# A change to a kernel

A Trainium2 kernel in raw Bass. Each change is traced through the code before it is run; then its result is given, and at the end why.

## The inputs

From the reference program:

~~~python
kernel_name = 'mk_conv_seq_d1_conv_nhwc64_566d78'
_drawn_inputs = setup_inputs
def setup_inputs(seed: int = 0):
    np.random.seed(seed)
    _w = jnp.asarray
    def _rec_inputs():
        import jax
        import jax.numpy as jnp
        _gk = jax.random.key(seed)
        x = 7.22e-05 + 1 * jax.random.normal(jax.random.fold_in(_gk, 1), (8, 128, 128, 64), jnp.float32)
        return x
    x = _rec_inputs()
    def _L0_conv_setup():
        import jax, jax.numpy as jnp
        import numpy as np
        KR = 3
        def _neighborhood(x):
            B, H, W, C = x.shape
            xp = jnp.pad(x, ((0, 0), (1, 1), (1, 1), (0, 0)))
            views = [xp[:, 1 + i:1 + i + H, 1 + j:1 + j + W, :] for i in (-1, 0, 1) for j in (-1, 0, 1)]
            return jnp.stack(views, axis=3)
        def _conv(x, w, b):
            return jax.lax.conv_general_dilated(x, w, window_strides=(1, 1), padding='SAME', dimension_numbers=('NHWC', 'HWIO', 'NHWC')) + b
        key = jax.random.key(seed)
        ks = jax.random.split(key, 10)
        B, H, W, D = (8, 128, 128, 64)
        g = lambda k, shape, fan: jax.random.normal(k, shape, jnp.float32) * np.float32(1.0 / np.sqrt(fan))
        return {'x': jax.random.normal(ks[0], (B, H, W, D), jnp.float32), 'Q_P': g(ks[1], (D, D), D), 'K_P': g(ks[2], (D, D), D), 'V_P': g(ks[3], (D, D), D), 'ff1_kernel': g(ks[4], (3, 3, D, D), 9 * D), 'ff1_bias': jax.random.normal(ks[5], (D,), jnp.float32) * 0.01, 'ff2_kernel': g(ks[6], (3, 3, D, 2 * D), 9 * D), 'ff2_bias': jax.random.normal(ks[7], (2 * D,), jnp.float32) * 0.01, 'ff3_kernel': g(ks[8], (3, 3, 2 * D, D), 9 * 2 * D), 'ff3_bias': jax.random.normal(ks[9], (D,), jnp.float32) * 0.01}
    _L0_conv_all = _L0_conv_setup()
    _L0_conv_in = {k: v for k, v in _L0_conv_all.items() if k in ('Q_P', 'K_P', 'V_P', 'ff1_kernel', 'ff1_bias', 'ff2_kernel', 'ff2_bias', 'ff3_kernel', 'ff3_bias', )}
    del _L0_conv_all
    return {
        "x": x,
        "L0_conv_Q_P": _L0_conv_in["Q_P"],
        "L0_conv_K_P": _L0_conv_in["K_P"],
        "L0_conv_V_P": _L0_conv_in["V_P"],
        "L0_conv_ff1_kernel": _L0_conv_in["ff1_kernel"],
        "L0_conv_ff1_bias": _L0_conv_in["ff1_bias"],
        "L0_conv_ff2_kernel": _L0_conv_in["ff2_kernel"],
        "L0_conv_ff2_bias": _L0_conv_in["ff2_bias"],
        "L0_conv_ff3_kernel": _L0_conv_in["ff3_kernel"],
        "L0_conv_ff3_bias": _L0_conv_in["ff3_bias"],
    }
def setup_inputs(seed=0):
    import zlib
    import numpy as np
    out = dict(_drawn_inputs(seed))
    spreads = {}
    factors = {'L0_conv_ff1_bias': 21.716, 'L0_conv_ff2_bias': 8.0, 'L0_conv_ff3_bias': 8.0}
    for name, (base, spread) in spreads.items():
        noise = np.random.default_rng([zlib.crc32(name.encode()), seed]).standard_normal(out[name].shape)
        drawn = base * np.exp(spread * noise) if base else spread * noise
        out[name] = jnp.asarray(drawn.astype(out[name].dtype))
    for name, factor in factors.items():
        out[name] = (out[name] * factor).astype(out[name].dtype)
    return out
~~~

## The kernel

This version passes the check below. Parts that the changes do not touch are left out, as marked.

~~~python
from contextlib import ExitStack
import concourse.bass as bass
from concourse import mybir
import numpy as np
F32 = mybir.dt.float32
F32R = mybir.dt.float32r
BF16 = mybir.dt.bfloat16
ALU = mybir.AluOpType
ACT = mybir.ActivationFunctionType
AX_X = mybir.AxisListType.X
IMAGES, H, W, C = 8, 128, 128, 64
PAIRS = IMAGES // 2
BAND = 8
BANDS = H // BAND
STEPS = BANDS + 1
ALL_STEPS = PAIRS * STEPS
PATCH = 8
HALO = PATCH + 2
KEYS = HALO * HALO
PATCHES = W // PATCH
GROUP = 4
GROUPS = PATCHES // GROUP
HALF = PATCHES // 2
# ... lines 24 to 31 stand in the diff
FULL = slice(0, 128)
LOWER, UPPER = slice(0, C), slice(C, 128)
STREAMS = (2, 1, 0, 3)
# ... lines 35 to 46 stand in the diff
    return (0, 1) if k == DRAIN else (0, RP)
def pairs3(k):
# ... lines 49 to 53 left out
def build(nc, x_bands, x_keys, qt2, kt, vbd, w1, w2, w3, b1, b2, b3, window, eye, eye16, out):
    with ExitStack() as ctx:
        def sb(name, shape, dt):
            return ctx.enter_context(nc.sbuf_tensor(name, shape, dt))
        def pb(name, shape):
            return ctx.enter_context(nc.psum_tensor(name, shape, F32))
        def sem(name):
            return ctx.enter_context(nc.semaphore(name))
# ... lines 62 to 67 left out
        w2l = sb("w2l", [128, 4, 4, 128], F32R)
# ... lines 69 to 80 left out
        rq = sb("rq", [128, PATCHES, C], F32)
        negmax = sb("negmax", [128, GROUPS, GROUP], F32)
        expsum = sb("expsum", [128, GROUPS, GROUP], F32)
# ... lines 84 to 90 stand in the diff
        m2_sb = sb("m2_sb", [128, 2, RP, 2, WT], F32)
        size = RP * 2 * W
# ... lines 93 to 103 left out
        raws = []
# ... lines 105 to 107 left out
            at += n
        half1 = work[:, at:at + 512].rearrange("c (i s n) -> c i s n", i=2, s=2)
# ... lines 110 to 120 stand in the diff
        w_ready = sem("w_ready")
        zeroed = sem("zeroed")
        pool_zeroed = sem("pool_zeroed")
        qk_done = sem("qk_done")
        qk_ready = sem("qk_ready")
        xc_in = sem("xc_in")
        xk_in = sem("xk_in")
        xr_in = sem("xr_in")
        r_done = [sem(f"r{i}_done") for i in range(2)]
        xs_in = sem("xs_in")
        v_done = sem("v_done")
        r_ready = sem("r_ready")
        scores_done = sem("scores_done")
        max_done = sem("max_done")
        exp_done = sem("exp_done")
        inv_done = sem("inv_done")
        prob_ready = sem("prob_ready")
        turned = sem("turned")
        probt_ready = sem("probt_ready")
        mixed = sem("mixed")
        y_ready = sem("y_ready")
        t_ready = sem("t_ready")
# ... lines 143 to 145 left out
        phase_begun = sem("phase_begun")
        act_read = sem("act_read")
        dve_read = sem("dve_read")
        sum_done = sem("sum_done")
        relu_done = sem("relu_done")
        dt_done = sem("dt_done")
        du_high = sem("du_high")
        du_low = sem("du_low")
        d_done = {CONV1: sem("du_done"), ODD: sem("dodd_done"), EVEN: sem("deven_done")}
        out_ready = sem("out_ready")
        sent = sem("sent")
        t_kept = sem("t_kept")
        u_kept = sem("u_kept")
        v_kept = sem("v_kept")
# ... lines 160 to 177 stand in the diff
            return G * ACT_READS + (which + 1 + ACT_READS - ACT_READS * behind - (1 if G is FINAL else 0))
        def middle_read(G, which, behind=0):
            n = {CONV1: 1, CONV3: 3, ODD: 5, EVEN: 6}[which]
            return G * DVE_READS + (n + DVE_READS - DVE_READS * behind - (2 if G is FINAL else 0))
        def outer_read(G, which, behind=0):
            n = {CONV1: 2, CONV3: 4, ODD: 7, EVEN: 8}[which]
            return G * DVE_READS + (n + DVE_READS - DVE_READS * behind - (2 if G is FINAL else 0))
        def relus(G, which, behind=0):
            return G * RELUS + ({CONV1: 1, ODD: 2, EVEN: 3}[which] - RELUS * behind)
# ... lines 187 to 193 stand in the diff
            wait(stage, 1)
            engine.tensor_tensor(mid[:, 0], half, g1, ALU.add)
# ... lines 196 to 219 left out
        def _(sp):
# ... lines 221 to 225 left out
            def load_xc(b):
                sp.dma_start(xc[:], x_bands[b]).then_inc(xc_in, 16)
            def load_xs(b):
                for rows, image in ((LOWER, UPPER), (UPPER, LOWER)):
                    sp.dma_start(xs[rows], x_bands[b][image, 1:1 + BAND, 1 + W // 2:1 + W]).then_inc(xs_in, 16)
            def load_xk(b):
                sp.dma_start(xk[:], x_keys[b]).then_inc(xk_in, 16)
            def load_xr(b):
                for i in range(2):
                    for odd, rows in ((i, LOWER), (1 - i, UPPER)):
                        sp.dma_start(xr[rows, :, i],
                                     x_bands[b][i * C:i * C + C, 1 + odd:1 + BAND:2, 1:1 + W]).then_inc(xr_in, 16)
            def keep(to, at, par, lo):
                for i, rows, image in ((0, FULL, FULL), (1, LOWER, UPPER), (1, UPPER, LOWER)):
                    sp.dma_start(kept[rows, to, at:at + 2, i],
                                 tf[image, par, lo:lo + 2, i, 1:1 + W]).then_inc(carried, 16)
            def keep_first(to, par):
                keep(to, 2, par, 0)
            def keep_last(to, par):
# ... lines 245 to 266 stand in the diff
                sp.wait_ge(out_ready, G + 1)
                first = (G + p) * RP
                if k == 1:
                    to = slots[:, bass.ds(first - RP, 12)].rearrange("c (n s) i w -> c n s i w", s=6)[:, :, 0:2]
                    sp.dma_start(to, sums[CONV3].rearrange("c (n s) i w -> c n s i w", n=2)).then_inc(sent, 16)
# ... lines 272 to 296 stand in the diff
                    sp.dma_start(t[:, 0:1].bitcast(F32), t[:, RP:RP + 1].bitcast(F32)).then_inc(u_kept, 16)
            schedule(sp, step)
            store(FINAL, PAIRS - 1, LAST)
            sp.wait_ge(sent, 16 * (FINAL + 2))
# ... lines 301 to 315 stand in the diff
                near, far = xc[:, 1:1 + BAND, 1:65], xs[:]
# ... lines 317 to 323 stand in the diff
            banks = [[both[:, n, 0:GROUP * KEYS].rearrange("q (a n) -> q a n", n=KEYS) for n in range(2)]
                     for both in score_banks]
            def masks(half):
                mask = window_sb[:].rearrange("q (o n) -> q o n", o=1).broadcast_to([128, GROUP, KEYS])
                for n, swap in ((0, False), (1, True)):
                    for rows in (LOWER, UPPER):
                        to = (UPPER if rows is LOWER else LOWER) if swap else rows
                        nc.tensor.matmul(banks[half][n][to], eye16_sb[rows, rows], mask[rows], start=True, stop=False)
            def scores(b, half):
                for a in range(GROUP):
                    for n, swap in ((0, False), (1, True)):
                        patch = half * HALF + n * GROUP + a
                        for rows in (LOWER, UPPER):
                            to = (UPPER if rows is LOWER else LOWER) if swap else rows
                            mm = nc.tensor.matmul(banks[half][n][to, a], rq[rows, patch],
                                                  xc[rows, :, patch * PATCH:patch * PATCH + HALO],
# ... lines 340 to 347 stand in the diff
                        last = nc.tensor.transpose(score_banks[half][0:KEYS, n, a * C:(a + 1) * C],
                                                   prob[rows, 2 * half + a // GROUP, a % GROUP], eye_sb[rows, rows])
                        if a == HALF - 1:
                            last.then_inc(turned, 1)
            def mix(b, half):
                if half == 0:
                    pe.wait_ge(xk_in, b * 16 + 16)
                pe.wait_ge(probt_ready, b * 2 + (half + 1))
                for a in range(HALF):
                    patch = half * HALF + a
                    for i, image in enumerate((LOWER, UPPER)):
# ... lines 359 to 366 stand in the diff
                    for i, image in ((1, UPPER), (0, LOWER)):
                        to = UPPER if odd != i else LOWER
                        bank = far_banks[to, i].rearrange("c (a r s) -> c a r s", r=RP, s=PATCH)
                        mm = nc.tensor.matmul(bank, v_sb[image, image], moving[image, :, odd::2], start=True, stop=True)
                        mm.then_inc(v_done, 1)
            def tap1(k, i, m, n, rows, o, s, start, stop):
# ... lines 373 to 375 left out
                bank = conv_banks[:, i if m in (1, 2) else 2 + i]
                mm = nc.tensor.matmul(bank[(LOWER, UPPER)[o], n * 256 + lo * 64:n * 256 + hi * 64],
                                      w1f[i][rows, m, s, o * C:o * C + C], dt[rows, lo + s:hi + s, m, i],
# ... lines 379 to 394 stand in the diff
                for n, m in enumerate((0, 3) if outer else (2, 1)):
                    for i, rows, o in ((0, LOWER, 0), (0, UPPER, 1), (1, UPPER, 0), (1, LOWER, 1)):
# ... lines 397 to 407 stand in the diff
                bank = conv_banks[:, bank_of(CONV3, j)]
                def tap(odd, s, start, stop):
                    rows, source = (LOWER, UPPER)[odd], (dodd, deven)[s % 2]
# ... lines 411 to 428 left out
            def tap2(k, which, j, rows, s, w, d, start, stop):
                lo, hi = pairs2(k)
                spans = [(lo, hi)]
                if k == 0 and (which, rows) == (EVEN, LOWER) and s == 0:
                    spans = [(0, 1), (2, RP)]
# ... lines 434 to 444 stand in the diff
                    pe.wait_ge(du_high, G * 2 + 1)
# ... lines 446 to 459 stand in the diff
                pe.wait_ge(du_low, G * 2 + (j // 2 + 1))
                for s in range(2):
# ... lines 462 to 474 left out
            pe.wait_ge(const_in, 16 * 9)
            nc.tensor.matmul(near_banks[:, 0, 0:C], qt_sb[:], kt_sb[:], start=True, stop=True).then_inc(qk_done, 1)
# ... lines 477 to 565 stand in the diff
        def _(act):
            def exps(b, g):
                act.wait_ge(max_done, b * GROUPS + (g + 1))
                for a in range(GROUP):
                    last = nc.scalar.activation(prob[:, g, a], score_banks[g // 2][:, g % 2, a * KEYS:(a + 1) * KEYS],
                                                ACT.Exp, bias=negmax[:, g, a:a + 1],
                                                accum_out=expsum[:, g, a:a + 1])
                last.then_inc(exp_done, 1)
            def keep_y(b, half):
                act.wait_ge(mixed, b * 2 + (half + 1))
                nc.scalar.copy(y[:, half * HALF:half * HALF + HALF],
                               near_banks[:, half].rearrange("c (a n) -> c a n", n=C)).then_inc(y_ready, 1)
# ... lines 578 to 584 stand in the diff
                               score_banks[half][0:KEYS].rearrange("n i (a q) -> n i a q", q=C)).then_inc(probt_ready, 1)
            def keep_u2(G, k):
                lo, hi = pairs1(k)
                act.wait_ge(conv1_done, G * 8 + 4)
                act.wait_ge(dve_read, middle_read(G, ODD, 1))
                nc.scalar.copy(m2_sb[:, 0, lo:hi].rearrange("c s i w -> c i s w"),
                               conv_banks[:, 0:2, lo * 64:hi * 64].rearrange("c i (s w) -> c i s w",
                                                                             w=WT)).then_inc(act_read, 1)
            def keep_m2(G, k, which):
                lo, hi = pairs(which, k)
                act.wait_ge(tile_done, filled(G, which, 0))
                if which == CONV3:
# ... lines 597 to 603 stand in the diff
                act.wait_ge(d_done[CONV1], parts(G, 1, 1))
                lo, hi = pairs1(k)
                to = relued[CONV1]
                rows = LOWER if k == DRAIN else FULL
# ... lines 608 to 621 left out
            def u_high(G, k, part):
                act.wait_ge(d_done[CONV1], parts(G, part))
                if part == 0:
                    act.wait_ge(u_kept, G * 32 + 32)
                streams, n = PARTS[part], new_slots(CONV1, k)
# ... lines 627 to 668 stand in the diff
            schedule(act, step)
            keep_m2(FINAL, LAST, CONV3)
        @block.vector
        def _(dve):
            def max_scores(b, g):
                dve.wait_ge(scores_done, b * 8 + (4 * (g // 2) + 4))
                nc.vector.tensor_reduce(negmax[:, g],
                                        score_banks[g // 2][:, g % 2, 0:GROUP * KEYS].rearrange("q (a n) -> q a n",
                                                                                                n=KEYS),
                                        AX_X, ALU.max, negate=True).then_inc(max_done, 1)
            def scale(b, g):
                dve.wait_ge(exp_done, b * GROUPS + (g + 1))
                nc.vector.reciprocal(expinv[:, g], expsum[:, g]).then_inc(inv_done, 1)
                dve.wait_ge(inv_done, b * GROUPS + (g + 1))
                inv = expinv[:, g].rearrange("q (a o) -> q a o", o=1).broadcast_to([128, GROUP, KEYS])
                nc.vector.tensor_tensor(prob[:, g], prob[:, g], inv, ALU.mult).then_inc(prob_ready, 1)
# ... lines 685 to 694 left out
            def finish(G, k, b):
                lo, hi = pairs3(k)
                dve.wait_ge(dve_read, outer_read(G, CONV3))
                dve.wait_ge(carried, carries(k, b))
                o = sums[CONV3][:, lo:hi]
                nc.vector.scalar_tensor_tensor(o, o, 0.0, kept[:, k % 2, lo:hi], ALU.max,
                                               ALU.add).then_inc(out_ready, 1)
            def transform(to, src, slots, part, done):
                if part == 0:
                    x1, x2 = (src[:, 0:slots, :, c:c + W - 1:2] for c in (1, 2))
                    nc.vector.tensor_tensor(to[:, 0:slots, 2], x2, x1, ALU.subtract)
                    nc.vector.tensor_tensor(to[:, 0:slots, 1], x1, x2, ALU.add).then_inc(done, 1)
                else:
                    x0, x2 = (src[:, 0:slots, :, c:c + W].rearrange("c s i (w m) -> c m s i w", m=2) for c in (0, 2))
                    outer = to[:, 0:slots, 0:4:3].rearrange("c s m i w -> c m s i w")
                    nc.vector.tensor_tensor(outer, x0, x2, ALU.subtract).then_inc(done, 1)
            def t_inputs(G, b, par, part):
                if part == 0:
# ... lines 713 to 718 stand in the diff
                streams, n = PARTS[part], new_slots(CONV1, k)
                nc.vector.tensor_tensor(dul[:, 1:n + 1, streams], du[:, 0:n, streams],
# ... lines 721 to 727 stand in the diff
                dve.wait_ge(tile_done, filled(G, which, 1))
                if which == CONV3:
                    dve.wait_ge(sent, G * 16 + 16)
                if which == CONV3:
                    nc.vector.scalar_tensor_tensor(left, m1, bias[:, 2:3], m2, ALU.add, ALU.add)
                    nc.vector.scalar_tensor_tensor(right, m1, bias[:, 2:3], m2, ALU.add,
                                                   ALU.subtract).then_inc(dve_read, 1)
# ... lines 735 to 759 left out
            def outer3(G, k):
                lo, hi = pairs3(k)
                dve.wait_ge(tile_done, filled(G, CONV3, 3))
                dve.wait_ge(dve_read, middle_read(G, CONV3))
                for n in range(2):
                    m = conv_banks[:, bank_of(CONV3, 2 + n)].rearrange("c (s i w) -> c s i w", i=2, w=WT)[:, lo:hi]
                    o = sums[CONV3][:, lo:hi, :, n::2]
                    last = nc.vector.tensor_tensor(o, m, o, ALU.add)
# ... lines 768 to 774 stand in the diff
                nc.vector.tensor_tensor(both, m03, both, ALU.add).then_inc(dve_read, 1)
            def inputs(G, k, which, part, behind=0):
                if part == 0:
                    dve.wait_ge(relu_done, relus(G, which, behind))
                    if which != CONV1:
                        dve.wait_ge(v_kept, G * 32 + (32 - 32 * behind))
                transform(d_new[which], relued[which], new_slots(which, k), part, d_done[which])
# ... lines 782 to 785 left out
                    nc.vector.memset(tf[:, i, :, :, c:c + 1], 0.0)
# ... lines 787 to 846 stand in the diff
                    for which in (ODD, EVEN):
                        for part in range(2):
# ... lines 849 to 854 left out
        def _(pool):
# ... lines 856 to 863 left out
            for i, (credit, n) in enumerate((
# ... lines 865 to 871 stand in the diff
    from concourse.bass_utils import run_bass_kernel_spmd
    given = {n.removeprefix("L0_conv_"): np.asarray(a) for n, a in inputs.items()}
# ... lines 874 to 887 left out
    w1 = np.zeros((128, 2, 3, 128), f32)
    w2 = np.zeros((128, 4, 3, 128), f32)
    w3 = np.zeros((128, 4, 3, 128), f32)
# ... lines 891 to 938 left out
~~~

## The check

Each version is built for the chip and then run in the instruction-level simulator with its race detector on. The run must end, and the outputs must be finite and agree with the reference within bounds. A version can fail by a data race, a semaphore race, a deadlock, NaN or inf, wrong values, a read of memory that it has not written, or a refusal by the build. The simulator fills memory that was never written with NaN and refuses most reads of bytes that still belong to an earlier tile.

## Change 1, to the kernel above

~~~diff
--- before.py
+++ after.py
@@ -24,8 +24,8 @@
 WP = W + 2
 WT = W // 2
 RP = BAND // 2
-LOADS = PAIRS * BANDS + 3
 RUN = PAIRS * BANDS
+LOADS = RUN + 1
 FINAL = RUN + 1
 DRAIN, LAST = BANDS, BANDS + 1
 NEG = -3.0e38
@@ -35,12 +35,12 @@
 PARTS = (slice(1, 3), slice(0, 4, 3))
 CONV1, CONV3, ODD, EVEN = range(4)
 FILLS = 12
-ORDER3 = (0, 2, 1, 3)
 ACT_READS, DVE_READS, RELUS = 4, 8, 3
 def fill_of(which, j):
     return j if which == CONV3 else 4 + 2 * j + (which == EVEN)
 def bank_of(which, j):
-    return ORDER3.index(j) if which == CONV3 else 2 * (which == EVEN) + j % 2
+    return j if which == CONV3 else 2 * j + (which == EVEN)
+V, MIX, ASK = 1, 2, 3
 def pairs1(k):
     return (0, 1) if k == DRAIN else (0, RP)
 def pairs2(k):
@@ -84,7 +84,7 @@
         expinv = sb("expinv", [128, GROUPS, GROUP], F32)
         prob = sb("prob", [128, GROUPS, GROUP, KEYS], F32)
         probt = sb("probt", [KEYS, 2, 2, HALF, C], F32)
-        y = rq
+        y = sb("y", [128, PATCHES, C], F32)
         tf = sb("tf", [128, 2, RP, 2, WP], F32)
         kept = sb("kept", [128, 2, RP, 2, W], F32)
         relued = {w: sb(f"relued{w}", [128, RP, 2, WP], F32) for w in (CONV1, ODD, EVEN)}
@@ -110,11 +110,16 @@
         half2, half3 = (work[:, at + n:at + n + 512].rearrange("c (s n) -> c s n", s=4) for n in (512, 1024))
         w2_mid = dodd[:].rearrange("c s m i w -> c (s m i w)")[:, 0:1024].rearrange("c (m s n) -> c m s n", m=2, s=4)
         conv_banks = pb("conv_banks", [128, 4, 512])
-        near_banks = pb("near_banks", [128, 2, 512])
-        far_banks = pb("far_banks", [128, 2, 512])
+        side_banks = pb("side_banks", [128, 4, 512])
+        near_banks, far_banks = side_banks[:, 0:2], side_banks[:, 2:4]
+        r_banks = conv_banks[:, 2:4]
         score_banks = (near_banks, far_banks)
+        def conv2_bank(which, j):
+            return (conv_banks if j < 2 else side_banks)[:, bank_of(which, j % 2)]
         const_in = sem("const_in")
-        w_in = sem("w_in")
+        w1_in = sem("w1_in")
+        w2_in = sem("w2_in")
+        w3_in = sem("w3_in")
         w1_stage = [sem(f"w1{i}_stage") for i in range(2)]
         w2_stage = sem("w2_stage")
         w3_stage = sem("w3_stage")
@@ -160,18 +165,21 @@
         carried = sem("carried")
         block = ctx.enter_context(nc.Block())
         def schedule(eng, step):
-            def pair(p):
+            def pair(p, last=False):
                 g0 = p * BANDS
-                step(g0 + 1, p, 1, g0 + 2, 0, True)
-                with eng.Fori(0, (BANDS - 2) // 2) as h:
+                step(g0 + 1, p, 1, g0 + 2, 0, ASK)
+                with eng.Fori(0, (BANDS - 2) // 2 - (2 if last else 0)) as h:
                     for j in range(2):
-                        step(g0 + h * 2 + (2 + j), p, 2 + j, g0 + h * 2 + (3 + j), 1 - j, True)
-            step(0, None, 0, 1, 1, True)
+                        step(g0 + h * 2 + (2 + j), p, 2 + j, g0 + h * 2 + (3 + j), 1 - j, ASK)
+            step(0, None, 0, 1, 1, ASK)
             with eng.Fori(0, PAIRS - 1) as p:
                 pair(p)
-                step(p * BANDS + BANDS, p, 0, p * BANDS + (BANDS + 1), 1, True)
-            pair(PAIRS - 1)
-            step(RUN, PAIRS - 1, DRAIN, RUN, 0, False)
+                step(p * BANDS + BANDS, p, 0, p * BANDS + (BANDS + 1), 1, ASK)
+            pair(PAIRS - 1, True)
+            for n, att in enumerate((ASK, MIX, V, 0)):
+                G = RUN - 4 + n
+                step(G, PAIRS - 1, 2 + n % 2, G + 1, 1 - n % 2, att)
+            step(RUN, PAIRS - 1, DRAIN, RUN, 0, 0)
         def filled(G, which, j):
             return G * FILLS + (fill_of(which, j) + 1)
         def act_reads(G, which, behind=0):
@@ -187,7 +195,7 @@
         def parts(G, part, behind=0):
             return G * 2 + (part + 1 + 2 - 2 * behind)
         def carries(k, b):
-            return b * 96 + (48 if k == DRAIN else -48)
+            return b * 96 - {DRAIN: 0, LAST: 96}.get(k, 48)
         def split_weights(engine, wait, raw, wh, wl, mid, half, stage):
             g0, g1, g2 = (raw[:, :, t] for t in range(3))
             engine.tensor_tensor(half, g0, g2, ALU.add).then_inc(stage, 1)
@@ -245,22 +253,25 @@
                 keep(to, 0, par, 2)
             load_xc(0)
             load_xs(0)
+            sp.dma_start(raws[0], w1).then_inc(w1_in, 16)
+            for rows, other in ((LOWER, UPPER), (UPPER, LOWER)):
+                sp.dma_start(raws[1][rows], w1[other]).then_inc(w1_in, 16)
             load_xk(0)
+            sp.dma_start(raws[2], w2).then_inc(w2_in, 16)
             load_xr(0)
-            sp.dma_start(raws[0], w1).then_inc(w_in, 16)
-            for rows, other in ((LOWER, UPPER), (UPPER, LOWER)):
-                sp.dma_start(raws[1][rows], w1[other]).then_inc(w_in, 16)
-            for dst, src in zip(raws[2:], (w2, w3)):
-                sp.dma_start(dst, src).then_inc(w_in, 16)
-            sp.wait_ge(r_done[1], 2)
-            load_xs(1)
-            sp.wait_ge(scores_done, 8)
-            load_xc(1)
-            sp.wait_ge(mixed, 2)
-            load_xk(1)
+            sp.dma_start(raws[3], w3).then_inc(w3_in, 16)
+            for b in range(2):
+                sp.wait_ge(scores_done, b * 8 + 8)
+                load_xs(b + 1)
+                load_xc(b + 1)
+                sp.wait_ge(mixed, b * 2 + 2)
+                load_xk(b + 1)
             sp.wait_ge(t_ready, 2)
             load_xr(1)
             keep_first(1, 0)
+            sp.wait_ge(scores_done, 24)
+            load_xs(3)
+            load_xc(3)
             slots = out.rearrange("c g s i w -> c (g s) i w")
             def store(G, p, k):
                 lo, hi = pairs3(k)
@@ -272,25 +283,28 @@
                 else:
                     sp.dma_start(slots[:, bass.ds(first, hi - lo)], sums[CONV3][:, lo:hi]).then_inc(sent, 16)
             def step(G, p, k, b, par, att):
+                if att >= V:
+                    sp.wait_ge(t_ready, b * 2 + 2)
+                    load_xr(b + 1)
+                if att >= ASK:
+                    sp.wait_ge(scores_done, b * 8 + 24)
+                    load_xs(b + 3)
+                    load_xc(b + 3)
                 sp.wait_ge(conv1_done, G * 8 + 8)
                 sp.dma_start(dt[:, 0:1], dt[:, RP:RP + 1]).then_inc(t_kept, 16)
-                if att:
-                    sp.wait_ge(scores_done, b * 8 + 8)
-                    load_xs(b + 1)
-                    load_xc(b + 1)
+                if att >= MIX:
+                    sp.wait_ge(mixed, b * 2 + 4)
+                    load_xk(b + 2)
                 sp.wait_ge(tile_done, filled(G, CONV3, 3))
                 sp.dma_start(dodd[:, 0:2], dodd[:, RP:RP + 2]).then_inc(v_kept, 16)
                 sp.dma_start(deven[:, 0:1], deven[:, RP:RP + 1]).then_inc(v_kept, 16)
                 if p is not None:
                     store(G, p, k)
-                if att:
-                    sp.wait_ge(mixed, b * 2 + 2)
-                    load_xk(b + 1)
-                    sp.wait_ge(t_ready, b * 2 + 2)
-                    load_xr(b + 1)
+                else:
+                    sp.wait_ge(out_ready, G + 1)
                 if k != DRAIN:
                     keep_last(k % 2, k % 2)
-                if att:
+                if att >= V:
                     keep_first(k % 2, par)
                 sp.wait_ge(tile_done, filled(G, EVEN, 3))
                 for t in (duh, dul):
@@ -301,15 +315,14 @@
             sp.wait_ge(t_kept, 16 * (FINAL + 1))
             sp.wait_ge(u_kept, 32 * (FINAL + 1))
             sp.wait_ge(v_kept, 32 * FINAL)
-            sp.wait_ge(carried, 48 * (1 + 2 * RUN))
-            sp.wait_ge(xk_in, 16 * (LOADS - 1))
-            sp.wait_ge(xs_in, 32 * (LOADS - 1))
-            sp.wait_ge(xr_in, 64 * (LOADS - 1))
-            sp.wait_ge(xc_in, 16 * (LOADS - 1))
+            sp.wait_ge(carried, 48 * 2 * RUN)
+            sp.wait_ge(xk_in, 16 * LOADS)
+            sp.wait_ge(xs_in, 32 * LOADS)
+            sp.wait_ge(xr_in, 64 * LOADS)
+            sp.wait_ge(xc_in, 16 * LOADS)
         @block.tensor
         def _(pe):
-            def await_band(b):
-                pe.wait_ge(t_ready, b * 2)
+            def await_r(b):
                 pe.wait_ge(xc_in, b * 16 + 16)
                 pe.wait_ge(xs_in, b * 32 + 32)
             def r_product(b):
@@ -317,7 +330,7 @@
                 for n, band, done, swap in ((0, near, r_done[0], False), (1, far, r_done[1], True)):
                     for rows in (LOWER, UPPER):
                         to = (UPPER if rows is LOWER else LOWER) if swap else rows
-                        bank = far_banks[to, n].rearrange("c (a r s) -> c a r s", r=PATCH, s=PATCH)
+                        bank = r_banks[to, n].rearrange("c (a r s) -> c a r s", r=PATCH, s=PATCH)
                         nc.tensor.matmul(bank, qk[rows],
                                          band[rows].rearrange("c r (a s) -> c a r s", s=PATCH),
                                          start=True, stop=True).then_inc(done, 1)
@@ -340,8 +353,6 @@
                                                   start=False, stop=a == GROUP - 1)
                             if a == GROUP - 1:
                                 mm.then_inc(scores_done, 1)
-            def await_prob(b, half):
-                pe.wait_ge(prob_ready, b * GROUPS + (2 * half + 2))
             def turn(b, half):
                 for a in range(HALF):
                     for n, rows in enumerate((LOWER, UPPER)):
@@ -359,8 +370,6 @@
                         last = nc.tensor.matmul(near_banks[image, half, a * C:(a + 1) * C], xk[:, patch, image],
                                                 probt[:, half, i if a < GROUP else 1 - i, a], start=True, stop=True)
                 last.then_inc(mixed, 1)
-            def await_y(b):
-                pe.wait_ge(y_ready, b * 2 + 2)
             def v_product(b):
                 moving = y[:].rearrange("c a (r s) -> c a r s", s=PATCH)
                 for odd in range(2):
@@ -379,16 +388,11 @@
                                       start=start, stop=stop)
                 if stop:
                     mm.then_inc(conv1_done, 1)
-            def await_conv1(G, b, outer):
-                pe.wait_ge(dt_done, b * 2 - (0 if outer else 1))
-                if outer:
-                    pe.wait_ge(dve_read, outer_read(G, EVEN, 1))
-                else:
-                    pe.wait_ge(t_kept, G * 16 + 16)
-                    pe.wait_ge(dve_read, outer_read(G, ODD, 1))
-            def wholes(k, outer, first):
+            def wholes(k, outer, first, ahead=None):
                 for n, m in enumerate((0, 3) if outer else (2, 1)):
                     for i in range(2):
+                        if ahead and n == i == 1:
+                            ahead()
                         for o in ((0,) if k == DRAIN else (0, 1)):
                             tap1(k, i, m, n, FULL, o, o, first and n == 0, n == 1 and (k == DRAIN or not first))
             def quarters(k, outer, first):
@@ -397,11 +401,9 @@
                         if o == 1 or k != DRAIN:
                             tap1(k, i, m, n, rows, o, 1 - o, n == 0 and (first or k == DRAIN), n == 1 and not first)
             def conv3_tile(G, k, j, ahead=None):
-                if G is FINAL:
-                    pe.wait_ge(dve_read, outer_read(RUN, EVEN if j % 2 else ODD))
-                elif j == 0:
-                    pe.wait_ge(dve_read, middle_read(G, CONV1))
-                elif j == 1:
+                if j == 0:
+                    pe.wait_ge(dve_read, middle_read(RUN, EVEN) if G is FINAL else middle_read(G, CONV1))
+                elif j == 2 and G is not FINAL:
                     pe.wait_ge(dve_read, outer_read(G, CONV1))
                 lo, hi = pairs3(k)
                 m, part = STREAMS[j], j // 2
@@ -434,11 +436,11 @@
                 if k == 0 and (which, rows) == (ODD, UPPER) and s == 1:
                     spans = [(1, RP)]
                 for lo, hi in spans:
-                    mm = nc.tensor.matmul(conv_banks[:, bank_of(which, j), lo * 128:hi * 128],
+                    mm = nc.tensor.matmul(conv2_bank(which, j)[:, lo * 128:hi * 128],
                                           w[rows, STREAMS[j], 2 * (which == EVEN) + s],
                                           d[rows, lo + s:hi + s, STREAMS[j]], start=start, stop=stop)
                 return mm
-            def begin2(G, k, j, ahead=None):
+            def begin2(G, k, j, b, att):
                 if j == 0:
                     pe.wait_ge(act_read, act_reads(G, CONV3))
                     pe.wait_ge(dve_read, middle_read(G, CONV3))
@@ -446,14 +448,18 @@
                 elif j == 1:
                     pe.wait_ge(dve_read, outer_read(G, CONV3))
                 elif j == 2:
-                    pe.wait_ge(act_read, act_reads(G, EVEN))
+                    if att == ASK:
+                        pe.wait_ge(probt_ready, b * 2 + 5)
+                    elif att == MIX:
+                        pe.wait_ge(y_ready, b * 2 + 4)
                     pe.wait_ge(du_high, G * 2 + 2)
                 elif j == 3:
-                    pe.wait_ge(dve_read, middle_read(G, EVEN))
+                    if att == ASK:
+                        pe.wait_ge(probt_ready, b * 2 + 6)
+                    elif att:
+                        pe.wait_ge(t_ready, b * 2 + 2)
                 for s in range(2):
                     for w in (w2h, w2l):
-                        if ahead and s == 1 and w is w2l:
-                            ahead()
                         tap2(k, EVEN, j, LOWER, 1 - s, w, duh, s == 0 and w is w2h, False)
                         tap2(k, ODD, j, UPPER, s, w, duh, s == 0 and w is w2h, False)
             def go_on2(G, k, j):
@@ -477,89 +483,124 @@
             pe.wait_ge(qk_ready, 1)
             pe.wait_ge(xc_in, 16)
             pe.wait_ge(xs_in, 32)
-            r_product(0)
-            masks(0)
-            pe.wait_ge(r_ready, 1)
-            scores(0, 0)
-            pe.wait_ge(r_ready, 2)
-            masks(1)
-            scores(0, 1)
-            for half in range(2):
-                await_prob(0, half)
-                turn(0, half)
-            for half in range(2):
-                mix(0, half)
-            await_y(0)
-            v_product(0)
+            for b in range(3):
+                if b:
+                    await_r(b)
+                    pe.wait_ge(r_ready, b * 2)
+                    pe.sem_inc(phase_begun)
+                r_product(b)
+                if b:
+                    pe.wait_ge(probt_ready, b * 2)
+                    pe.sem_inc(phase_begun)
+                masks(0)
+                pe.wait_ge(r_ready, b * 2 + 1)
+                scores(b, 0)
+                masks(1)
+                pe.wait_ge(r_ready, b * 2 + 2)
+                scores(b, 1)
+                for half in range(2):
+                    pe.wait_ge(prob_ready, b * GROUPS + (2 * half + 2))
+                    turn(b, half)
+                if b < 2:
+                    pe.wait_ge(probt_ready, b * 2 + 2)
+                    mix(b, 0)
+                    mix(b, 1)
+                    pe.wait_ge(y_ready, b * 2 + 2)
+                if b == 0:
+                    v_product(0)
+                    pe.wait_ge(t_ready, 2)
             pe.wait_ge(w_ready, 3)
             pe.wait_ge(pool_zeroed, 1)
-            await_band(1)
+            pe.wait_ge(probt_ready, 6)
+            pe.wait_ge(dt_done, 2)
+            await_r(3)
+            def await_next(G, b, att):
+                if G is not RUN:
+                    pe.wait_ge(dve_read, middle_read(G, EVEN))
+                    if att:
+                        pe.wait_ge(dt_done, b * 2 + 2)
+                    else:
+                        pe.wait_ge(t_kept, G * 16 + 32)
+                    if att == ASK:
+                        await_r(b + 3)
+            def await_v(G, b, att):
+                if att:
+                    pe.wait_ge(dve_read, outer_read(G, EVEN, 1))
+                    pe.wait_ge(y_ready, b * 2 + 2)
+                if att == ASK:
+                    pe.wait_ge(r_ready, b * 2 + 6)
+            def await_turn(b):
+                pe.wait_ge(y_ready, b * 2 + 4)
+                pe.wait_ge(prob_ready, b * GROUPS + 3 * GROUPS)
+            def values_and_scores(b, att):
+                if att:
+                    v_product(b)
+                if att == ASK:
+                    masks(0)
+                    scores(b + 2, 0)
+                    pe.wait_ge(t_ready, b * 2 + 2)
+                    pe.sem_inc(phase_begun)
+                    masks(1)
+                    scores(b + 2, 1)
             def step(G, k, b, att):
-                if att:
-                    r_product(b)
-                    masks(0)
-                await_conv1(G, b, False)
+                if att == ASK:
+                    r_product(b + 2)
                 if k in (0, DRAIN):
-                    wholes(k, False, True)
+                    wholes(k, False, True, lambda: await_v(G, b, att))
                     quarters(k, False, False)
-                    if att:
-                        pe.wait_ge(r_ready, b * 2 + 2)
-                        pe.sem_inc(phase_begun)
-                        scores(b, 0)
-                        masks(1)
-                        scores(b, 1)
-                    await_conv1(G, b, True)
+                    values_and_scores(b, att)
                     wholes(k, True, True)
                     quarters(k, True, False)
                 else:
-                    pe.sem_inc(phase_begun)
                     quarters(k, False, True)
-                    pe.wait_ge(r_ready, b * 2 + 1)
-                    pe.sem_inc(phase_begun)
-                    scores(b, 0)
-                    wholes(k, False, False)
-                    await_conv1(G, b, True)
-                    pe.wait_ge(r_ready, b * 2 + 2)
-                    pe.sem_inc(phase_begun)
+                    wholes(k, False, False, lambda: await_v(G, b, att))
+                    if att:
+                        v_product(b)
                     quarters(k, True, True)
-                    masks(1)
-                    scores(b, 1)
+                    if att == ASK:
+                        masks(0)
+                        scores(b + 2, 0)
+                        pe.wait_ge(t_ready, b * 2 + 2)
+                        pe.sem_inc(phase_begun)
+                        masks(1)
+                        scores(b + 2, 1)
                     wholes(k, True, False)
-                for j in range(4):
-                    conv3_tile(G, k, j, (lambda: await_prob(b, 0)) if att and j == 3 else None)
-                if att:
-                    turn(b, 0)
-                begin2(G, k, 0)
+                conv3_tile(G, k, 0)
+                conv3_tile(G, k, 1)
+                if att >= MIX:
+                    if att == ASK:
+                        pe.wait_ge(exp_done, b * GROUPS + (2 * GROUPS + 2))
+                    mix(b + 1, 0)
+                    mix(b + 1, 1)
+                conv3_tile(G, k, 2)
+                conv3_tile(G, k, 3, (lambda: await_turn(b)) if att == ASK else None)
+                if att == ASK:
+                    turn(b + 2, 0)
+                    turn(b + 2, 1)
+                begin2(G, k, 0, b, att)
                 go_on2(G, k, 0)
-                begin2(G, k, 1, (lambda: await_prob(b, 1)) if att else None)
-                if att:
-                    turn(b, 1)
+                begin2(G, k, 1, b, att)
                 go_on2(G, k, 1)
                 end2(G, k, 0)
                 end2(G, k, 1)
-                if att:
-                    mix(b, 0)
-                    mix(b, 1)
-                begin2(G, k, 2)
+                begin2(G, k, 2, b, att)
                 go_on2(G, k, 2)
-                if att:
-                    await_y(b)
-                    pe.sem_inc(phase_begun)
-                    v_product(b)
-                begin2(G, k, 3)
+                begin2(G, k, 3, b, att)
                 go_on2(G, k, 3)
                 end2(G, k, 2)
-                end2(G, k, 3, (lambda: await_band(b + 1)) if k != DRAIN else None)
-            def pair(g0):
-                step(g0 + 1, 1, g0 + 2, True)
-                with pe.Fori(0, BANDS - 2) as h:
-                    step(g0 + h + 2, 2, g0 + h + 3, True)
-            step(0, 0, 1, True)
-            with pe.Fori(0, PAIRS - 1) as p:
+                end2(G, k, 3, lambda: await_next(G, b, att))
+            def pair(g0, last=False):
+                step(g0 + 1, 1, g0 + 2, ASK)
+                with pe.Fori(0, BANDS - 2 - (3 if last else 0)) as h:
+                    step(g0 + h + 2, 2, g0 + h + 3, ASK)
+            step(0, 0, 1, ASK)
+            for p in range(PAIRS - 1):
                 pair(p * BANDS)
-                step(p * BANDS + BANDS, 0, p * BANDS + (BANDS + 1), True)
-            pair(RUN - BANDS)
-            step(RUN, DRAIN, RUN, False)
+                step(p * BANDS + BANDS, 0, p * BANDS + (BANDS + 1), ASK)
+            pair(RUN - BANDS, True)
+            for n, att in enumerate((MIX, V, 0)):
+                step(RUN - 3 + n, 2, RUN - 2 + n, att)
+            step(RUN, DRAIN, RUN, 0)
             for j in range(4):
                 conv3_tile(FINAL, LAST, j)
         @block.scalar
@@ -578,7 +619,7 @@
             def keep_r(b, half):
                 act.wait_ge(r_done[half], b * 2 + 2)
                 nc.scalar.copy(rq[:, half * HALF:half * HALF + HALF],
-                               far_banks[:, half].rearrange("c (a n) -> c a n", n=C)).then_inc(r_ready, 1)
+                               r_banks[:, half].rearrange("c (a n) -> c a n", n=C)).then_inc(r_ready, 1)
             def keep_turned(b, half):
                 act.wait_ge(turned, b * 4 + (2 * half + 2))
                 nc.scalar.copy(probt[:, half],
@@ -597,7 +638,8 @@
                     act.wait_ge(dve_read, middle_read(RUN, EVEN) if G is FINAL else middle_read(G, EVEN, 1))
                 else:
                     act.wait_ge(dve_read, middle_read(G, CONV1 if which == ODD else CONV3))
-                bank = conv_banks[:, bank_of(which, 0)].rearrange("c (s i w) -> c s i w", i=2, w=WT)
+                bank = (conv_banks[:, 0] if which == CONV3 else conv2_bank(which, 0)).rearrange("c (s i w) -> c s i w",
+                                                                                                i=2, w=WT)
                 nc.scalar.copy(m2_sb[:, which % 2, lo:hi], bank[:, lo:hi]).then_inc(act_read, 1)
             def relu_conv1(G, k):
                 act.wait_ge(dve_read, outer_read(G, CONV1))
@@ -627,42 +669,47 @@
                 nc.scalar.copy(duh[:, 1:n + 1, streams], du[:, 0:n, streams]).then_inc(du_high, 1)
             act.wait_ge(const_in, 16 * 9)
             act.wait_ge(zeroed, 1)
-            for half in range(2):
-                keep_r(0, half)
-            for g in range(GROUPS):
-                exps(0, g)
-            for half in range(2):
-                keep_turned(0, half)
-            for half in range(2):
-                keep_y(0, half)
+            for b in range(3):
+                for half in range(2):
+                    keep_r(b, half)
+                for g in range(GROUPS):
+                    exps(b, g)
+                for half in range(2):
+                    keep_turned(b, half)
+                if b < 2:
+                    for half in range(2):
+                        keep_y(b, half)
             act.wait_ge(pool_zeroed, 1)
             def step(G, p, k, b, par, att):
-                if att:
-                    keep_r(b, 0)
+                if att == ASK:
+                    keep_r(b + 2, 0)
                 if p is not None:
                     relu_conv2(G, None, ODD, 1)
-                if att:
-                    keep_r(b, 1)
+                if att == ASK:
+                    keep_r(b + 2, 1)
                 if p is not None:
                     relu_conv2(G, None, EVEN, 1)
                 keep_u2(G, k)
-                if att:
-                    for g in range(3):
-                        exps(b, g)
+                if att == ASK:
+                    exps(b + 2, 0)
                 relu_conv1(G, k)
-                if att:
-                    exps(b, 3)
+                if att == ASK:
+                    exps(b + 2, 1)
                 keep_m2(G, k, CONV3)
+                if att == ASK:
+                    exps(b + 2, 2)
                 u_high(G, k, 0)
+                if att == ASK:
+                    exps(b + 2, 3)
                 u_high(G, k, 1)
-                if att:
-                    keep_turned(b, 0)
-                    keep_turned(b, 1)
+                if att >= MIX:
+                    keep_y(b + 1, 0)
+                    keep_y(b + 1, 1)
+                if att == ASK:
+                    keep_turned(b + 2, 0)
+                    keep_turned(b + 2, 1)
                 keep_m2(G, k, ODD)
                 keep_m2(G, k, EVEN)
-                if att:
-                    keep_y(b, 0)
-                    keep_y(b, 1)
                 if k == DRAIN:
                     relu_conv2(G, k, ODD)
                     relu_conv2(G, k, EVEN)
@@ -713,6 +760,8 @@
                     dve.wait_ge(t_ready, b * 2 + 2)
                     if G is not None:
                         dve.wait_ge(t_kept, G * 16 + 32)
+                    else:
+                        dve.wait_ge(pool_zeroed, 1)
                 transform(dt[:, 1:RP + 1], tf[:, par], RP, part, dt_done)
             def u_low(G, k, part):
                 dve.wait_ge(du_high, G * 2 + (part + 1))
@@ -721,7 +770,8 @@
                                         duh[:, 1:n + 1, streams].bitcast(F32), ALU.subtract).then_inc(du_low, 1)
             def middle(G, k, which):
                 lo, hi = pairs(which, k)
-                bank = conv_banks[:, bank_of(which, 1)].rearrange("c (s i w) -> c s i w", i=2, w=WT)
+                bank = (conv_banks[:, 1] if which == CONV3 else conv2_bank(which, 1)).rearrange("c (s i w) -> c s i w",
+                                                                                                i=2, w=WT)
                 m1, m2 = bank[:, lo:hi], m2_sb[:, which % 2, lo:hi]
                 left, right = (sums[which][:, lo:hi, :, n::2] for n in range(2))
                 dve.wait_ge(act_read, act_reads(G, which))
@@ -768,7 +818,7 @@
                 last.then_inc(dve_read, 1)
             def outer(G, k, which, behind=0):
                 lo, hi = pairs(which, k)
-                m03 = conv_banks[:, bank_of(which, 2):bank_of(which, 3) + 1, lo * 128:hi * 128]
+                m03 = side_banks[:, which == EVEN::2, lo * 128:hi * 128]
                 both = sums[which][:, lo:hi].rearrange("c s i (w n) -> c n (s i w)", n=2)
                 dve.wait_ge(tile_done, filled(G, which, 3) if not behind else G * FILLS + (fill_of(which, 3) + 1 - FILLS))
                 dve.wait_ge(dve_read, middle_read(G, which, behind))
@@ -787,60 +837,66 @@
             nc.vector.memset(expsum[:], 0.0).then_inc(zeroed, 1)
             dve.wait_ge(qk_done, 1)
             nc.vector.tensor_copy(qk[:], near_banks[:, 0, 0:C]).then_inc(qk_ready, 1)
-            for g in range(GROUPS):
-                max_scores(0, g)
-            for g in range(GROUPS):
-                scale(0, g)
-            dve.wait_ge(w_in, 80)
+            def attend(b):
+                for g in range(GROUPS):
+                    max_scores(b, g)
+                for g in range(GROUPS):
+                    scale(b, g)
+            attend(0)
+            dve.wait_ge(w1_in, 48)
             for i in range(2):
                 last = whole_weights(nc.vector, dve.wait_ge, raws[i], w1f[i], half1[:, i], w1_stage[i])
             last.then_inc(w_ready, 1)
+            add_x(None, 0, 0, 1)
+            add_x(None, 0, 0, 0)
+            attend(1)
+            dve.wait_ge(w2_in, 16)
             dve.wait_ge(pool_zeroed, 1)
             split_weights(nc.vector, dve.wait_ge, raws[2], w2h, w2l, w2_mid, half2, w2_stage).then_inc(w_ready, 1)
-            add_x(None, 0, 0, 1)
-            add_x(None, 0, 0, 0)
+            attend(2)
             dve.wait_ge(w_ready, 3)
-            t_inputs(None, 0, 0, 0)
+            for part in range(2):
+                t_inputs(None, 0, 0, part)
             def step(G, p, k, b, par, att):
                 if p is not None:
                     outer(G, None, ODD, 1)
-                if k != DRAIN:
-                    dve.wait_ge(t_kept, G * 16 + 16)
-                    t_inputs(None, b - 1, k % 2, 1)
-                if p is not None:
                     outer(G, None, EVEN, 1)
                     inputs(G, None, ODD, 0, 1)
+                    inputs(G, None, ODD, 1, 1)
                 if att:
-                    max_scores(b, 0)
+                    add_x(k, b, par, 1)
+                    add_x(k, b, par, 0)
                 if p is not None:
                     inputs(G, None, EVEN, 0, 1)
                 middle1(G, k)
-                if att:
-                    for g in range(1, GROUPS):
-                        max_scores(b, g)
+                if att == ASK:
+                    max_scores(b + 2, 0)
+                    max_scores(b + 2, 1)
                 outer1(G, k)
+                if att == ASK:
+                    max_scores(b + 2, 2)
+                    max_scores(b + 2, 3)
                 if p is not None:
                     inputs(G, None, EVEN, 1, 1)
-                    inputs(G, None, ODD, 1, 1)
                 inputs(G, k, CONV1, 0)
                 inputs(G, k, CONV1, 1)
+                if att == ASK:
+                    scale(b + 2, 0)
+                middle(G, k, CONV3)
+                if att == ASK:
+                    scale(b + 2, 1)
+                u_low(G, k, 0)
+                if att == ASK:
+                    scale(b + 2, 2)
+                    scale(b + 2, 3)
+                u_low(G, k, 1)
+                outer3(G, k)
+                finish(G, k, b)
                 if att:
-                    scale(b, 0)
-                    scale(b, 1)
-                middle(G, k, CONV3)
-                u_low(G, k, 0)
-                outer3(G, k)
-                if att:
-                    scale(b, 2)
-                    scale(b, 3)
-                u_low(G, k, 1)
-                finish(G, k, b)
+                    t_inputs(G, b, par, 0)
+                    t_inputs(G, b, par, 1)
                 middle(G, k, ODD)
                 middle(G, k, EVEN)
-                if att:
-                    add_x(k, b, par, 1)
-                    add_x(k, b, par, 0)
-                    t_inputs(G, b, par, 0)
                 if k == DRAIN:
                     for which in (ODD, EVEN):
                         outer(G, k, which)
@@ -865,7 +921,7 @@
                     (act_read, ACT_READS), (dve_read, DVE_READS), (d_done[CONV1], 2), (d_done[ODD], 2),
                     (d_done[EVEN], 2), (sent, 32), (t_kept, 16), (u_kept, 32), (pool_zeroed, 1))):
                 nc.gpsimd.memset(credits[:, i:i + 1], 0.0).then_inc(credit, n)
-            pool.wait_ge(w_in, 80)
+            pool.wait_ge(w3_in, 16)
             whole_weights(nc.gpsimd, pool.wait_ge, raws[3], w3f, half3, w3_stage).then_inc(w_ready, 1)
 def kernel(**inputs):
     import concourse.bacc as bacc
~~~

### Trace

1. Hunks in order.
 - LOADS becomes 65. CONV3 tile j goes in bank j; conv2 j=0,1 use conv banks 0-3 and j=2,3 use side banks.
 - `y` gets its own 4096 B per partition. `near_banks`/`far_banks` become views of `side_banks`; `r_banks` is conv banks 2,3. `w_in` splits in three.
 - `schedule` gets levels V, MIX, ASK and four peeled steps; `carries` changes.
 - SP: the prologue loads more bands, and steps load xr(b+1), xs/xc(b+3), xk(b+2).
 - PE: r and scores handle b+2, mix b+1, v b. ACT and DVE are reordered to match.

2. Trip counts. PAIRS=4, BANDS=16, RUN=64. In the last pair `schedule` gives G=49, then (14//2-2)*2=10 steps 50..59, then 60 ASK, 61 MIX, 62 V, 63 none, 64 DRAIN. PE: 49, then 14-3=11 ASK steps 50..60, then 61 MIX, 62 V, 63 none. They agree. Bands: G=60 has b=61 and scores 63; G=61 mixes 63; G=62 runs v of 63. Every band is covered once.

3. Load counts. xs/xc: 0..3 in the prologue, b+3=4..64 in G=0..60, so 65. xk: 0,1,2, then b+2=3..64 over G=0..61, 65. xr: 0,1, then 2..64 over G=0..62, 65. The final waits use LOADS=65, and index 64 is the last of 65 bands. The host lines that shape `x_bands` are left out.

4. `carried`: each keep adds 48. Before step G the total is 48+96G = 96b-48, the default. Step 63 does only keep_last, giving 6144; DRAIN waits 64*96=6144. The old LAST formula met its final total of 6192 with b=65, and 65*96-96=6144 now. Final wait 48*128=6144. Equal.

5. Conv banks 0-3 through a step. `r_product(b+2)` writes banks 2,3, last used by conv2 j=1. `await_next` waits `middle_read(G, EVEN)`, and `middle` itself waits `act_read`, so banks 0,1 are free too. Outer conv1 writes 2,3 only after `await_v`, whose `r_ready, b*2+6` is exactly both copies of b+2. `conv3_tile` j=0 waits middle CONV1 (0,1), j=2 waits outer CONV1 (2,3). `begin2` j=0 waits act and middle CONV3, j=1 outer CONV3. For FINAL, j=0 waits `middle_read(RUN, EVEN)`, which covers all four.

6. Side banks. Before v(b) in far, `await_v` waits `outer_read(G, EVEN, 1)`, which follows both outers. masks(0)/scores(b+2,0) use near, also free then. masks(1) follows `t_ready, b*2+2`, so add_x has read far. Can mix(b+1) overwrite unread scores in near? It waits `exp_done` (b+2)*4+2, groups 0 and 1, both near banks. turn(b+2) waits `y_ready` (b+1)*2+2 and `prob_ready` (b+2)*4+4. begin2 j=2,3 wait `probt_ready` (b+2)*2+1 and +2.

7. Side banks in the peeled steps. MIX: near waits y(b+1), far waits t_ready(b). V: j=3 waits t_ready. At G=63 nothing waits explicitly on the outers of G=62, yet `begin2` j=2 waits `du_high, G*2+2`; that needs CONV1 inputs, issued by DVE after `outer(G, None, EVEN, 1)` and after its result was used through relu. Ordered.

8. `outer` reads `side_banks[:, which == EVEN::2]`: ODD gives banks 0,2, EVEN 1,3. `conv2_bank(which,2)` is 0+even and j=3 is 2+even. Two rows of banks against `c n (s i w)`: shapes match, one PSUM tensor input.

9. SBUF reuse. y: v_product(b) precedes mix(b+1) on PE, where matmuls complete in order, and keep_y waits `mixed`. rq: keep_r(b+2) waits r_done, behind scores(b+1). probt: keep_turned(b+2) waits `turned`, behind mix(b+1). xk(b+2) waits mixed b*2+4, both halves of b+1. xc(b+3) waits (b+2)*8+8. xr(b+1) waits t_ready(b). prob: exps(b+2) follow scores(b+2), behind turn(b+1).

10. dt. t_inputs(G,b) waits `t_kept, G*16+32`; with the 16 credit this is step G's copy, itself after conv1_done. dt_done after step G is 2b+2, as `await_next` wants. G=63 waits t_kept directly, enough for DRAIN, which reads dt[0].

11. Prologue. b=1: r_product after r_ready 2; masks(0) after y_ready 2; masks(1) after t_ready 2. t_ready needs DVE add_x(0), which needs attend(0), w1 (48) and xr(0), all loaded ahead of any later SP wait. b=2: near free by y_ready 4, far by probt_ready 4. First step has b=1: v(1) reads y of band 1, mix(2) uses probt of band 2, await_r(3) matches the load after scores 24.

12. Is there a cycle? SP step G first waits t_ready(b). PE reaches v(b) needing y(b) from the prior step, r_ready(b+2) and the prior outers. ACT's keep_r half 1 sits behind relu ODD, released by DVE's first outer. DVE's add_x comes after inputs ODD, whose `v_kept` is G*32, SP's step G-1. None needs SP step G. Later: PE tile 3 may wait for scale(3); DVE reaches scale 3 before `outer3`, needing only tile 1, exps and du_high part 0, while ACT orders exps 2, u_high 0, exps 3. keep_y needs mixed, issued before tile 2. `await_next` sits in end2 j=3, while `middle` EVEN needs no conv2 tile past j=1. No cycle appears.

13. Moved ahead of `pool_zeroed`: add_x(0), hence SP's `keep_first(1, 0)`, which writes `kept[:,1,2:4]`. Does Pool zero `kept` or `tf`? tf's borders are memset on the Vector engine; the t_inputs hunk adds a `pool_zeroed` wait, though DVE already waits it before the w2 split. What Pool zeroes is left out, so kept's clearing cannot be decided here. With w2_mid in dodd, the w2 split still waits `pool_zeroed`.

14. Counters in `finish`: with no store, the new `else` waits `out_ready, G+1` before keep_last rewrites kept[0]. Space: y adds 4096 B; the total cannot be formed from the printed lines.

15. Weighing: bank hand-offs, counts and progress all close. The riskiest new access is mix(b+1) into near banks holding scores of b+2, closed by `pe.wait_ge(exp_done, b * GROUPS + (2 * GROUPS + 2))`. The residual doubt is the order of the first keep against Pool's zeroing. The forecast is a pass.

Verdict before the run: it passes the check (chance of passing: 71 in 100).

### Result

The version passed the check. It also gave the right result on a Trainium2 chip.

## Why change 1 passed

A near version failed with a data race:

~~~text
RaceCondition: Single-core race (core 0)
READ(kept) without proper synchronization with prior op WRITE(kept) that updates carried to 64, but this READ only waited on carried >= 48. The prior op is SDMA packets on HWDGE queue of SP (qSPDynamicHW) engines 0,1,2,3,4,5,6,7,8,9,10,11,12,13,14,15 (#51 on engine 0).
Prior Instruction I-114 :  SP DMACopy out=[dt.float32@kept_set:[[2048, 128], [256, 2], [1, 128]]] in=[dt.float32@tf_set+521:[[2080, 128], [260, 2], [1, 128]]] queue=qSPDynamicHW mode=Copy oob_is_err=True cce_op=AluOpType.bypass single_packet=False ant_dge_precooked=False  update:S[carried]+=16
[cut]
~~~

From that version to this one:

~~~diff
--- before.py
+++ after.py
@@ -301,4 +301,6 @@
                 if p is not None:
                     store(G, p, k)
+                else:
+                    sp.wait_ge(out_ready, G + 1)
                 if k != DRAIN:
                     keep_last(k % 2, k % 2)
~~~

The easiest place to break was step 0, the only one with `p` None and so no `store`. `keep_last(0, 0)` overwrites `kept[:, 0, 0:2]`, while `finish` of the same step reads `kept[:, k % 2, lo:hi]`.

Previously SP waited for `t_ready, b * 2 + 2` before `keep_last`, and the Vector queue issued `add_x` after `finish`. That wait therefore covered the read. This change puts `add_x` before `finish` and moves SP's wait to the head of its step, so it no longer does. In later steps `store` waits `out_ready, G + 1`. In step 0 the new `else` with `sp.wait_ge(out_ready, G + 1)` does the same, and `finish` raises `out_ready` on completion.

The near version lacks only those two lines. Its message names I-114, which copies from `tf_set+521` to `kept_set`: 521 = 2 × 260 + 1, slot 2 of parity 0. That is the FULL copy of `keep_last(0, 0)`, raising `carried` from 48 to 64. The reader waited for 48, which is `carries(0, 1)` = 96 - 48, and the repair waits on `out_ready`, which `finish` raises in the printed code. The reader is therefore `finish` of step 0. The rule, from the message and the code: waiting for 48 orders the reader after the earlier copies, while nothing held this overwrite until the read ended.

The trace in hindsight. The forecast was right. Step 14 reached the deciding line, "the new `else` waits `out_ready, G+1` before keep_last rewrites kept[0]", but did not say that moving `add_x` had removed the older cover. Step 15 named `mix(b+1)` the riskiest access instead.

Step 12 is false in "needing only tile 1, exps and du_high part 0": `middle` for CONV3 also waits `sent, G * 16 + 16` and `act_read, act_reads(G, CONV3)`. The `sent` value needs no store later than that of step G-1 (32 + 16(G-1)). The `act_read` value comes from `keep_m2(G, k, CONV3)`, which the Scalar queue issues before `exps(b + 2, 2)` and which, of this step's CONV3 tiles, needs only tile 0; its `dve_read` wait is for the step before. No cycle follows from either.

Step 4's b=65 for the last `finish` was inferred from left-out lines. Step 13's doubt about Pool's zeroing and step 14's open space total rested on them too; the check and chip run found no fault there.

To carry over. When a producer's work moves ahead of a buffer's last read, check every branch that rewrites the buffer, including the first step that skips the store, for a wait that still covers that read.
